# A change to a kernel

A Trainium2 kernel in raw Bass. Each change is traced through the code before it is run; then its result is given, and at the end why.

## The inputs

From the reference program:

~~~python
kernel_name = 'mk_seq_preln_d2_jaxref_r8_2b0eb3'
~~~

The reference program's inputs, by name, type and shape:

~~~text
L0_attn_x: float32 [4, 1024, 128]
L0_attn_ln1_g: float32 [128]
L0_attn_ln1_b: float32 [128]
L0_attn_Wq: float32 [128, 1024]
L0_attn_bq: float32 [1024]
L0_attn_Wk: float32 [128, 1024]
L0_attn_bk: float32 [1024]
L0_attn_Wv: float32 [128, 1024]
L0_attn_bv: float32 [1024]
L0_attn_Wg: float32 [128, 1024]
L0_attn_bg: float32 [1024]
L0_attn_decay_logit: float32 [16]
L0_attn_Wo: float32 [1024, 128]
L0_attn_bo: float32 [128]
L0_attn_ln2_g: float32 [128]
L0_attn_ln2_b: float32 [128]
L0_attn_W1: float32 [128, 512]
L0_attn_b1: float32 [512]
L0_attn_W2: float32 [512, 128]
L0_attn_b2: float32 [128]
L0_ffn_Wg: float32 [128, 16]
L0_ffn_bg: float32 [16]
L0_ffn_bias: float32 [16]
L0_ffn_W1: float32 [16, 128, 256]
L0_ffn_b1: float32 [16, 256]
L0_ffn_W2: float32 [16, 256, 128]
L0_ffn_b2: float32 [16, 128]
L1_attn_Wq: float32 [128, 128]
L1_attn_bq: float32 [128]
L1_attn_Wk: float32 [128, 128]
L1_attn_bk: float32 [128]
L1_attn_Wv: float32 [128, 128]
L1_attn_bv: float32 [128]
L1_attn_Wo: float32 [128, 128]
L1_attn_bo: float32 [128]
L1_ffn_Wq: float32 [128, 128]
L1_ffn_bq: float32 [128]
L1_ffn_Wk: float32 [128, 128]
L1_ffn_bk: float32 [128]
L1_ffn_Wv: float32 [128, 128]
L1_ffn_bv: float32 [128]
L1_ffn_Wo: float32 [128, 128]
L1_ffn_bo: float32 [128]
L1_ffn_Wg: float32 [128, 8]
L1_ffn_bg: float32 [8]
L1_ffn_W1: float32 [8, 128, 512]
L1_ffn_b1: float32 [8, 512]
L1_ffn_W2: float32 [8, 512, 128]
L1_ffn_b2: float32 [8, 128]
L1_ffn_g1: float32 [128]
L1_ffn_be1: float32 [128]
L1_ffn_g2: float32 [128]
L1_ffn_be2: float32 [128]
~~~

## The kernel

This version passes the check below. Parts that the changes do not touch are left out, as marked.

~~~python
import numpy as np
import concourse.bass as bass
from concourse import mybir
from contextlib import ExitStack, contextmanager
F32 = mybir.dt.float32
F32R = mybir.dt.float32r
U32 = mybir.dt.uint32
ALU = mybir.AluOpType
ACT = mybir.ActivationFunctionType
AX = mybir.AxisListType
B, L, D = 4, 1024, 128
P = 128
NT = L // P
HALF = 512
NH = L // HALF
TPH = HALF // P
# ... lines 17 to 19 left out
GH = 4
NG = HEADS // GH
GR = GH * DH
VW = 32
# ... lines 24 to 27 left out
                ("att0_bq", 1), ("att0_bk", 1), ("att0_bqr", 1), ("att0_bkr", 1),
                ("att1_bq", 1), ("att1_bk", 1), ("att1_bqr", 1), ("att1_bkr", 1), ("head_mask", GH)):
    COLS[name] = (at, at + n)
    at += n
NCOLS = at
ROWS = {name: i for i, name in enumerate(("bo", "b2", "att0_bv", "att0_bo", "att1_bv", "att1_bo",
# ... lines 34 to 42 stand in the diff
@contextmanager
def stage(nc, *names):
    with ExitStack() as ctx:
        sems = [ctx.enter_context(nc.semaphore(n)) for n in names]
        with nc.Block() as block:
            yield (block, *sems)
        for s in sems:
            nc.gpsimd.sem_clear(s)
        nc.all_engine_barrier()
def chain(eng, sem):
    done = [0]
    def link(ins):
        done[0] += 1
# ... lines 56 to 64 stand in the diff
            for i in range(NT):
                last = dve.bn_stats(t["stats"][:, i, :], src[:, i, :])
            link(last)
            for i in range(NT):
                last = dve.bn_aggr(t["mv"][:, i, :], t["stats"][:, i, :])
            link(last)
            dve.tensor_scalar(t["var"][:, :], t["mv"][:, :, 1], EPS, None, ALU.add).then_inc(var_ready, 1)
            dve.wait_ge(std_ready, 1)
# ... lines 73 to 77 left out
            for i in range(NT):
                last = dve.tensor_scalar(dst[:, i, :], src[:, i, :], t["mv"][:, i, 0:1], t["rstd"][:, i:i + 1],
                                         ALU.subtract, ALU.mult)
                if row_gain is None:
                    last.then_inc(tile_ready, 1)
            if row_gain is not None:
# ... lines 84 to 93 stand in the diff
            act.activation(t["std"][:, :], t["var"][:, :], ACT.Sqrt).then_inc(std_ready, 1)
            if dst_t is None:
                return
            for h in range(NH):
                act.wait_ge(turned, TPH * (h + 1))
                out, bank = dst_t[:, h * HALF:(h + 1) * HALF], t["psum"][:, h, :]
                if gain is None:
                    act.activation(out, bank, ACT.Copy)
                else:
                    act.activation(out, bank, ACT.Identity, scale=gain, bias=shift)
        @block.tensor
        def _(pe):
            if dst_t is None:
                return
            for i in range(NT):
                pe.wait_ge(tile_ready, i + 1)
                pe.transpose(t["psum"][:, i // TPH, (i % TPH) * P:(i % TPH + 1) * P], dst[:, i, :],
                             t["ident"][:, :]).then_inc(turned, 1)
def recurrence(nc, t, w):
    units = [(c, h) for c in range(CH) for h in range(NH)]
    NB, LAG, BANKS = 3, 2, 6
    psum, col, y_t = t["psum"], t["col"], t["y_t"]
    with stage(nc, "proj_done", "act_used", "dve_used", "scanned", "gated", "out_done", "x_added") as \
            (block, proj_done, act_used, dve_used, scanned, gated, out_done, x_added):
        @block.tensor
        def _(pe):
# ... lines 120 to 128 left out
            def output(u):
                c, h = units[u]
                pe.wait_ge(gated, u + 1)
                for i in range(TPH):
                    last = pe.matmul(psum[:, BANKS + h, i * P:(i + 1) * P], t["gated"][:, u % NB, i * P:(i + 1) * P],
# ... lines 134 to 143 left out
        def _(act):
            for u, (c, h) in enumerate(units):
                act.wait_ge(proj_done, 4 * u + 1)
                if u >= 2:
                    act.wait_ge(dve_used, 2 * (u - 2) + 1)
                act.activation(t["v"][:, u % 2, :], psum[:, 4 * u % BANKS, :], ACT.Identity,
                               bias=col("bv", c)).then_inc(act_used, 1)
                act.wait_ge(proj_done, 4 * u + 3)
                if u >= 2:
                    act.wait_ge(dve_used, 2 * (u - 2) + 2)
                act.activation(t["g"][:, u % 2, :], psum[:, (4 * u + 2) % BANKS, :], ACT.Sigmoid,
                               bias=col("bg", c)).then_inc(act_used, 1)
# ... lines 156 to 181 left out
        def _(pool):
            pool.tensor_tensor(t["x2"][:, :, :], t["xn"][:, :, :], t["row"]("bo"), ALU.add).then_inc(x_added, 1)
            for u in range(len(units)):
                pool.wait_ge(scanned, u + 1)
                pool.wait_ge(dve_used, 2 * u + 2)
                if u >= NB:
                    pool.wait_ge(out_done, u - NB + 1)
                pool.tensor_tensor(t["gated"][:, u % NB, :], t["state"][:, u % 2, :], t["qg"][:, u % 2, :],
                                   ALU.mult).then_inc(gated, 1)
def feed_forward(nc, t, w):
    psum, col = t["psum"], t["col"]
    with stage(nc, "hidden", "gelued", "out_done", "x_step") as (block, hidden, gelued, out_done, x_step):
        @block.tensor
        def _(pe):
# ... lines 196 to 202 left out
            for i in range(NT):
                for f in range(FF):
                    last = pe.matmul(psum[:, 6 + i // TPH, (i % TPH) * P:(i % TPH + 1) * P],
# ... lines 206 to 209 left out
        def _(act):
            for n in range(FF * NH):
                f, h = n // NH, n % NH
                act.wait_ge(hidden, n + 1)
                act.activation(t["ffh"][:, f, h * HALF:(h + 1) * HALF], psum[:, n % 6, :], ACT.Gelu,
                               bias=col("b1", f)).then_inc(gelued, 1)
        @block.gpsimd
        def _(pool):
            link = chain(pool, x_step)
            link(pool.tensor_tensor(t["x"](), t["x"](), t["x2"][:, :, :], ALU.add))
            link(pool.tensor_tensor(t["x"](), t["x"](), t["row"]("b2"), ALU.add))
        @block.vector
        def _(dve):
            dve.wait_ge(x_step, 2)
            for h in range(NH):
                dve.wait_ge(out_done, TPH * (h + 1))
                s = slice(h * TPH, (h + 1) * TPH)
                dve.tensor_tensor(t["x"](h * TPH, TPH), psum[:, 6 + h, :].rearrange("p (a d) -> p a d", d=D),
                                  t["x"](h * TPH, TPH), ALU.add)
def pick_two(dve, link, t, layer, E, to_exp, exped):
    lg, mx, ix, sel, wt, tmp = (t[k] for k in ("lg", "mx8", "ix8", "sel", "wt", "tmp2"))
# ... lines 231 to 238 left out
    for i in range(B * NT):
        last = dve.max(mx[:, i, :], lg[:, i, :])
    link(last)
    for i in range(B * NT):
        last = dve.max_index(ix[:, i, :], mx[:, i, :], lg[:, i, :])
# ... lines 244 to 255 left out
def route(nc, t, layer, E, tiles):
    psum, T, TE = t["psum"], B * NT, B * NT * E
    lg, sel, oh0, oh1, both, pos, cnt, upto = (t[k] for k in ("lg", "sel", "oh0", "oh1", "both", "pos", "cnt", "upto"))
    per, end, base = t["per"], t["end"], t["base"]
    L3 = [P, T, E]
    iota = t["iota"]
    with stage(nc, "step", "to_exp", "exped", "both_ready", "counted") as \
            (block, step, to_exp, exped, both_ready, counted):
        @block.scalar
        def _(act):
            act.wait_ge(to_exp, 1)
            if layer:
                act.activation(lg[:, :, :], lg[:, :, :], ACT.Exp).then_inc(exped, 1)
            else:
                act.activation(t["tmp2"][:, :, 1], t["tmp2"][:, :, 0], ACT.Exp).then_inc(exped, 1)
        @block.tensor
        def _(pe):
            pe.wait_ge(both_ready, 1)
            both_flat = both[:, :, :].rearrange("p t e -> p (t e)")
            pe.matmul(psum[:, 0, 0:TE], t["before"][:, :], both_flat, start=True, stop=True)
            pe.matmul(psum[:, 1, 0:TE], t["ones"][:, :], both_flat, start=True, stop=True).then_inc(counted, 1)
        @block.vector
        def _(dve):
# ... lines 279 to 284 left out
            dve.sem_inc(both_ready, 1)
            dve.wait_ge(counted, 1)
            link(dve.tensor_copy(cnt[:, :, :], psum[:, 1, 0:TE].rearrange("p (t e) -> p e t", e=E)))
            link(dve.tensor_tensor_scan(upto[:, :, :].rearrange("p e t -> p (e t)"), t["keep"][:, 0:TE],
                                        cnt[:, :, :].rearrange("p e t -> p (e t)"), 0.0, ALU.mult, ALU.add))
# ... lines 290 to 293 left out
            link(dve.tensor_tensor_scan(end[:, 0:E], t["ones"][:, 0:E], per[:, 0:E], 0.0, ALU.mult, ALU.add))
            link(dve.tensor_tensor(base[:, 0:E], end[:, 0:E], per[:, 0:E], ALU.subtract))
            link(dve.tensor_scalar(base[:, 0:E], base[:, 0:E], float(P), None, ALU.mult))
            link(dve.tensor_tensor(pos[:, :, :], psum[:, 0, 0:TE].rearrange("p (t e) -> p t e", e=E),
                                   cnt[:, :, :].rearrange("p e t -> p t e"), ALU.add))
            link(dve.tensor_tensor(pos[:, :, :], pos[:, :, :], base[:, 0:E].unsqueeze(1).to_broadcast(L3), ALU.add))
            dve.tensor_tensor(oh0[:, :, :], oh0[:, :, :], pos[:, :, :], ALU.mult)
# ... lines 301 to 361 stand in the diff
            def up(i):
                pe.wait_ge(x_ready, i + 1)
                pe.wait_ge(staged, i + 1)
                if i >= 2:
                    pe.wait_ge(activated, F * (i - 1))
                for f in range(F):
                    last = pe.matmul(psum[:, 2 + i % 2, f * P:(f + 1) * P],
                                     t["stage"][:, i % NST, W1 + f * P:W1 + (f + 1) * P], t["x_t"][:, i % 2, :],
                                     start=True, stop=True)
                last.then_inc(hidden, 1)
            def down(i):
                pe.wait_ge(activated, F * (i + 1))
                if i >= 2:
                    pe.wait_ge(y_ready, i - 1)
                for f in range(F):
                    last = pe.matmul(psum[:, 4 + i % 2, 0:P], t["hid"][:, i % 2, f, :],
                                     t["stage"][:, i % NST, W2 + f * P:W2 + (f + 1) * P],
                                     start=(f == 0), stop=(f == F - 1))
                last.then_inc(y_done, 1)
# ... lines 381 to 388 left out
        def _(act):
            for i in range(KT):
                act.wait_ge(hidden, i + 1)
                if i >= 2:
                    act.wait_ge(y_done, i - 1)
                for f in range(F):
                    act.activation(t["hid"][:, i % 2, f, :], psum[:, 2 + i % 2, f * P:(f + 1) * P], func,
                                   bias=t["stage"][:, i % NST, B1 + f:B1 + f + 1]).then_inc(activated, 1)
        @block.vector
        def _(dve):
            def x_copy(i):
                dve.wait_ge(turned, i + 1)
                if i >= 2:
                    dve.wait_ge(hidden, i - 1)
                dve.tensor_copy(t["x_t"][:, i % 2, :], psum[:, i % 2, 0:P]).then_inc(x_ready, 1)
# ... lines 404 to 435 stand in the diff
            for i in range(NT):
# ... lines 437 to 445 stand in the diff
                last = pe.matmul(t["psum"][:, 0, i * E:(i + 1) * E], t["y_t"][:, i * P:(i + 1) * P],
                                 w.gate[layer][:, 0:E], start=True, stop=True)
            last.then_inc(done, 1)
        @block.vector
        def _(dve):
            v = t["lg"][:, bass.ds(b * NT, NT), :]
            dve.wait_ge(done, 1)
            dve.tensor_tensor(v, t["psum"][:, 0, 0:NT * E].rearrange("p (t e) -> p t e", e=E),
                              t["grow"](f"moe{layer}_bg", E), ALU.add).then_inc(step, 1)
# ... lines 455 to 476 stand in the diff
                sp.wait_ge(low, NH * (k + 1))
                sp.dma_start(t["parts"][bass.ds(b, 1), 2 * k + 1, :, :], a[lo][:, :].bitcast(F32)).then_inc(stored, 16)
            sp.wait_ge(stored, 64)
        @block.tensor
        def _(pe):
            for n, (k, h) in enumerate(jobs):
                if n >= 2:
                    pe.wait_ge(rot_used, n - 1)
                for i, m in enumerate(((wq, wqr), (wk, wkr))[k]):
                    pe.matmul(psum[:, 2 * (n % 2) + i, :], m, t["y_t"][:, h * HALF:(h + 1) * HALF],
                              start=True, stop=True).then_inc(proj_done, 1)
            for i in range(NT):
                last = pe.matmul(psum[:, 4 + i // TPH, (i % TPH) * P:(i % TPH + 1) * P], t["y_t"][:, i * P:(i + 1) * P],
                                 wv, start=True, stop=True)
                if i % TPH == TPH - 1:
                    last.then_inc(v_done, 1)
        @block.vector
        def _(dve):
            def take_low(n):
                k, h = jobs[n]
                s = slice(h * HALF, (h + 1) * HALF)
                hi, lo = ((a["qh"], a["ql"]), (a["kh"], a["kl"]))[k]
# ... lines 499 to 501 left out
            for n, (k, h) in enumerate(jobs):
                s = slice(h * HALF, (h + 1) * HALF)
                name = "qk"[k]
                dve.wait_ge(proj_done, 2 * n + 1)
                if n >= 2:
                    dve.wait_ge(summed, n - 1)
                    dve.wait_ge(low, n - 1)
                dve.scalar_tensor_tensor(a["ra"][:, n % 2, :], psum[:, 2 * (n % 2), :], col(f"att{layer}_b{name}"),
                                         t["cos"][:, s], ALU.add, ALU.mult).then_inc(rot_a, 1)
                dve.wait_ge(proj_done, 2 * n + 2)
                dve.scalar_tensor_tensor(a["rb"][:, n % 2, :], psum[:, 2 * (n % 2) + 1, :],
                                         col(f"att{layer}_b{name}r"), t["sin"][:, s],
                                         ALU.add, ALU.mult).then_inc(rot_used, 1)
                dve.wait_ge(rot_a, n + 1)
                dve.wait_ge(rot_used, n + 1)
                dve.tensor_tensor(a["rot"][:, n % 2, :], a["ra"][:, n % 2, :], a["rb"][:, n % 2, :],
                                  ALU.add).then_inc(summed, 1)
                if n:
                    take_low(n - 1)
            take_low(len(jobs) - 1)
            for h in range(NH):
                dve.wait_ge(v_done, h + 1)
                bias = t["rows"][:, ROWS[f"att{layer}_bv"]:ROWS[f"att{layer}_bv"] + 1, :].to_broadcast([P, TPH, D])
                dve.tensor_tensor(t["v_all"][:, bass.ds(b * NT + h * TPH, TPH), :],
# ... lines 526 to 532 stand in the diff
        def _(act):
            for n, (k, h) in enumerate(jobs):
                s = slice(h * HALF, (h + 1) * HALF)
                act.wait_ge(summed, n + 1)
                act.activation((a["qh"], a["kh"])[k][:, s], a["rot"][:, n % 2, :], ACT.Copy).then_inc(high, 1)
# ... lines 538 to 541 left out
M_BANK, NM = 3, 3
O_BANK = 6
def load_group(sp, t, a, b, g, place, sem):
    r = slice(g * GR, (g + 1) * GR)
    for i, (q, k) in enumerate(((0, 2), (0, 3), (1, 2))):
        rows = slice(i * GR, (i + 1) * GR)
        sp.dma_start(a["qs"][rows, g, :].bitcast(F32), t["parts"][bass.ds(b, 1), q, r, :]).then_inc(sem, 16)
        sp.dma_start(a["kf"][rows, place, :].bitcast(F32), t["parts"][bass.ds(b, 1), k, r, :]).then_inc(sem, 16)
def mask_group(pool, t, a, g, place, masked):
    for j in range(GH):
        pool.tensor_scalar(a["kp"][:, g, j, :], a["kf"][:, place, :].bitcast(F32),
                           t["col"]("head_mask", j), 1.0, ALU.mult, ALU.mult).then_inc(masked, 1)
# ... lines 554 to 557 left out
def attention_start(nc, t, a):
    psum = t["psum"]
    with stage(nc, "loaded0", "loaded1", "loaded2", "cleared", "masked", "filled", "used") as \
            (block, loaded0, loaded1, loaded2, cleared, masked, filled, used):
        loaded = (loaded0, loaded1, loaded2)
        @block.sync
        def _(sp):
            for g in range(3):
                if g >= NKF:
                    sp.wait_ge(masked, GH * (g - NKF + 1))
                load_group(sp, t, a, 0, g, g % NKF, loaded[g])
        @block.gpsimd
        def _(pool):
            link = chain(pool, cleared)
            link(pool.memset(a["v"][:, :, :, DH:DH + 1], 1.0))
            link(pool.memset(a["v"][:, :, :, DH + 1:VW], 0.0))
            for n in range(NKF):
                link(pool.memset(a["kf"][3 * GR:P, n, :].bitcast(F32), 1.0))
            for g in range(NG):
                link(pool.memset(a["qs"][3 * GR:P, g, :].bitcast(F32), 0.0))
            for g in range(3):
                pool.wait_ge(loaded[g], 96)
                mask_group(pool, t, a, g, g % NKF, masked)
        @block.tensor
        def _(pe):
            pe.wait_ge(loaded[0], 96)
            pe.wait_ge(cleared, 2 + NKF + NG)
            for n in range(UN * NH):
                u, h = divmod(n, NH)
                if u % NT == 0 and h == 0:
                    pe.wait_ge(masked, u // NT + 1)
                if n >= NM:
                    pe.wait_ge(used, n - NM + 1)
                score_for_maximum(pe, a, psum[:, M_BANK + n % NM, :], 0, u, h).then_inc(filled, 1)
        @block.vector
        def _(dve):
            for n in range(UN * NH):
                dve.wait_ge(filled, n + 1)
                dve.tensor_reduce(a["mh"][:, n // NH, n % NH:n % NH + 1], psum[:, M_BANK + n % NM, :],
                                  AX.X, ALU.max).then_inc(used, 1)
            dve.wait_ge(used, UN * NH)
            dve.tensor_reduce(a["mx"][:, 0, :], a["mh"][:, :, :], AX.X, ALU.max)
def attention(nc, t, w, layer, a, b):
    psum = t["psum"]
# ... lines 602 to 614 left out
    with stage(nc, "loaded0", "loaded1", "loaded2", "loaded3", "cleared", "masked", "v_set", "filled", "used",
# ... lines 616 to 619 left out
        loaded = (loaded0, loaded1, loaded2, loaded3)
        ahead = [(b, NG - 1)] + [((b + 1) % B, g) for g in range(NG - 1)]
        @block.sync
        def _(sp):
            for m, (seq, g) in enumerate(ahead):
                if m:
                    sp.wait_ge(scored, NH * UN * m)
                if m >= NKF:
                    sp.wait_ge(masked, GH * (m - NKF + 1))
                load_group(sp, t, a, seq, g, m % NKF, loaded[m])
# ... lines 630 to 644 left out
        def _(pe):
            made = [0]
            def fill(kind, g, u, h):
# ... lines 648 to 664 left out
                else:
                    pe.wait_ge(out_copied, g + 1)
                    for i in range(TPH):
                        q = (h * TPH + i) * P
                        last = pe.transpose(bank[:, i * P:(i + 1) * P], a["o_raw"][:, q:q + P], t["ident"][:, :])
# ... lines 670 to 679 left out
            def weigh(k):
# ... lines 681 to 684 left out
                for j in range(GH):
                    slot = (GH * i + j) % NP
                    last = pe.matmul(psum[GR * j:GR * j + VW, O_BANK + h, :], a["v"][:, i, GH * g + j, :],
# ... lines 688 to 710 left out
            for i in range(NT):
                pe.wait_ge(o_copied, i // TPH + 1)
                last = pe.matmul(psum[:, M_BANK + i // TPH, (i % TPH) * P:(i % TPH + 1) * P], t["y_t"][:, i * P:(i + 1) * P],
# ... lines 714 to 777 left out
def build(nc, x_in, cols_in, rows_in, gates_in, ident_in, cos_in, sin_in, diag_in, w0_in, wo_in, w1_in, w2_in,
          att_in, gate_in, consts_in, moe0_in, moe1_in, out):
    with ExitStack() as ctx:
        names = {}
        def sb(name, shape, dt=F32, where=ctx):
            names[name] = names.get(name, 0) + 1
            return where.enter_context(nc.sbuf_tensor(f"{name}_{names[name]}", shape, dt))
        t = {}
        t["psum"] = ctx.enter_context(nc.psum_tensor("psum", [P, 8, HALF], F32))
# ... lines 787 to 789 left out
        t["y_t"] = sb("y_t", [P, L])
        cols, rows, gates = sb("cols", [P, NCOLS]), sb("rows", [P, len(ROWS), D]), sb("gates", [P, len(GATES), 16])
# ... lines 792 to 794 left out
        t["moe_loaded"] = ctx.enter_context(nc.semaphore("moe_loaded"))
        t["first_loaded"] = ctx.enter_context(nc.semaphore("first_loaded"))
# ... lines 797 to 801 left out
        t["col"] = lambda name, i=0: cols[:, COLS[name][0] + i:COLS[name][0] + i + 1]
        t["row"] = lambda name: rows[:, ROWS[name]:ROWS[name] + 1, :].to_broadcast([P, NT, D])
        t["grow"] = lambda name, E: gates[:, GATES[name]:GATES[name] + 1, 0:E].to_broadcast([P, NT, E])
        w = Weights()
        att = sb("att", [P, 2, 6, P])
# ... lines 807 to 819 stand in the diff
        with stage(nc, "loaded", "decayed") as (block, loaded, decayed):
            @block.sync
            def _(sp):
                n = 0
                for to, of in ((cols[:, :], cols_in), (rows[:, :, :], rows_in), (gates[:, :, :], gates_in),
                               (t["ident"][:, :], ident_in),
                               (t["neg_diag"][3 * GR:P, :, :], diag_in), (att[:, :, :, :], att_in),
                               (gate_w[:, :, :], gate_in), (x_all[:, :, :], x_v)):
                    sp.dma_start(to, of).then_inc(loaded, 16)
                    n += 16
                sp.wait_ge(loaded, n)
            @block.scalar
            def _(act):
                act.wait_ge(loaded, 16 * 8)
                lo, hi = COLS["decay"]
                act.activation(t["decay"][:, :], cols[:, lo:hi], ACT.Sigmoid)
        out_v = out.rearrange("b (i p) d -> b p i d", p=P)
        with ExitStack() as scope:
# ... lines 838 to 841 left out
            for name, n in (("v", 2), ("g", 2), ("kv", 2), ("state", 2), ("qg", 2), ("gated", 3)):
                t[name] = sb(name, [P, n, HALF], where=scope)
            t["ffh"] = sb("ffh", [P, FF, L], where=scope)
            loads = [(w0[:, i, :], w0_in[i]) for i in range(4)]
            loads += [(wo[:, :, :], wo_in), (w.w1[:, :], w1_in), (w.w2[:, :, :], w2_in)]
# ... lines 847 to 862 stand in the diff
                normalise(nc, t, t["xn"], t["x2"], t["y_t"], t["col"]("ln1_g"), t["col"]("ln1_b"))
                recurrence(nc, t, w)
                normalise(nc, t, t["x2"], t["xn"], t["y_t"], t["col"]("ln2_g"), t["col"]("ln2_b"))
                feed_forward(nc, t, w)
        def mixture(layer, E, F, func, rounds, KT, prepare):
            W, tiles, T = 2 * F * P + F + D, rounds * KT, B * NT
            with ExitStack() as scope:
                t["E"] = E
                t["ew"] = sb("ew", [P, E, W], where=scope)
                nc.sync.dma_start(t["ew"][:, :, :], (moe0_in, moe1_in)[layer]).then_inc(t["moe_loaded"], 16)
# ... lines 873 to 878 left out
                consts = sb("consts", [P, NCONSTS], where=scope)
                for name, (lo, hi) in CONSTS.items():
                    t[name] = consts[:, lo:hi]
                t["mx8"], t["ix8"] = sb("mx8", [P, T, 8], where=scope), sb("ix8", [P, T, 8], U32, where=scope)
                t["sel"], t["tmp2"] = sb("sel", [P, T, 2], where=scope), sb("tmp2", [P, T, 2], where=scope)
# ... lines 884 to 890 stand in the diff
                    t["x"], t["n_view"] = view(x_all, b), view(n_all, b)
                    prepare(b)
                    logits(nc, t, w, layer, b, E)
# ... lines 894 to 910 stand in the diff
            with ExitStack() as scope:
                a = {}
                t["v_all"] = sb("v_all", [P, B * NT, D], where=scope)
                target = (x_all, n_all)[layer]
                with ExitStack() as inner:
# ... lines 916 to 920 left out
                    with stage(nc, "loaded") as (block, loaded):
                        @block.sync
                        def _(sp):
                            sp.dma_start(t["cos"][:, :], cos_in).then_inc(loaded, 16)
                            sp.dma_start(t["sin"][:, :], sin_in).then_inc(loaded, 16)
                            sp.wait_ge(loaded, 32)
                    if layer == 0:
                        fetch_first(inner)
                    with nc.Fori(0, B) as b:
# ... lines 930 to 940 stand in the diff
                a["kp"] = sb("kp", [P, NG, GH, L], F32R, where=scope)
                a["p"] = sb("p", [P, NP, L], where=scope)
                a["o_raw"] = sb("o_raw", [P, L], where=scope)
                a["o"] = t["x2"]
                a["mh"] = sb("mh", [P, UN, NH], where=scope)
# ... lines 946 to 951 left out
        mixture(1, 8, 4, ACT.Gelu, 4, 18,
                lambda b: normalise(nc, t, t["n_view"](), t["xn"], t["y_t"],
                                    row_gain=t["row"]("g1"), row_shift=t["row"]("be1")))
        with ExitStack() as scope:
            fetch_first(scope)
            with nc.Fori(0, B) as b:
# ... lines 958 to 974 stand in the diff
    def swap(a):
        s = np.reshape(a, (*a.shape[:-1], HEADS, 2, DH // 2))
        return np.reshape(s[..., ::-1, :], a.shape)
    c = np.zeros((P, NCOLS), np.float32)
    r = np.arange(P)
# ... lines 980 to 992 left out
    rows = {"bo": "L0_attn_bo", "b2": "L0_attn_b2", "att0_bv": "L1_attn_bv", "att0_bo": "L1_attn_bo",
# ... lines 994 to 1002 left out
    diag[np.arange(GR), np.arange(GR) % NT, :] = -1.0
    att = []
    for wq, wk, wv, wo in ((i["L1_attn_Wq"].T, i["L1_attn_Wk"].T, i["L1_attn_Wv"].T, i["L1_attn_Wo"].T),
                           (i["L1_ffn_Wq"], i["L1_ffn_Wk"], i["L1_ffn_Wv"], i["L1_ffn_Wo"])):
        att.append(np.stack([wq, wk, swap(wq), swap(wk), wv, wo], 1))
# ... lines 1008 to 1016 stand in the diff
        e = w1.shape[0]
        return np.concatenate([
            w1.transpose(1, 0, 2), np.reshape(np.reshape(w2, (e, -1, P, D)).transpose(2, 0, 1, 3), (P, e, -1)),
            np.reshape(b1, (e, -1, P)).transpose(2, 0, 1), np.broadcast_to(b2[None], (P, e, D))], 2)
    arrays = {
# ... lines 1022 to 1040 left out
~~~

## The check

Each version is built for the chip and then run in the instruction-level simulator with its race detector on. The run must end, and the outputs must be finite and agree with the reference within bounds. A version can fail by a data race, a semaphore race, a deadlock, NaN or inf, wrong values, a read of memory that it has not written, or a refusal by the build. The simulator fills memory that was never written with NaN and refuses most reads of bytes that still belong to an earlier tile.

## Change 1, to the kernel above

~~~diff
--- before.py
+++ after.py
@@ -34,9 +34,11 @@
                                           "g1", "be1", "g2", "be2"))}
 GATES = {name: i for i, name in enumerate(("moe0_bg", "moe0_bias", "moe1_bg", "iota"))}
 FIRST_LOADS = 7
+PLACES = 6
 SLOT_TILES = 80
 CONSTS, at = {}, 0
-for name, n in (("iota", 80), ("iota128", B * NT), ("keep", 16 * B * NT), ("before", P), ("ones", P)):
+for name, n in (("iota", P), ("iota128", B * NT), ("keep", 16 * B * NT), ("before", P), ("ones", P),
+                ("place", 2 * B * NT), ("unfilled", SLOT_TILES)):
     CONSTS[name] = (at, at + n)
     at += n
 NCONSTS = at
@@ -56,9 +58,9 @@
         ins.then_inc(sem, 1)
         eng.wait_ge(sem, done[0])
     return link
-def normalise(nc, t, src, dst, dst_t=None, gain=None, shift=None, row_gain=None, row_shift=None, fetched=()):
-    with stage(nc, "dve_step", "var_ready", "std_ready", "tile_ready", "turned", "turned_used") as \
-            (block, dve_step, var_ready, std_ready, tile_ready, turned, turned_used):
+def normalise(nc, t, src, dst, dst_t=None, gain=None, shift=None, row_gain=None, row_shift=None, ahead=None):
+    with stage(nc, "dve_step", "var_ready", "std_ready", "tile_ready", "turned", "fetched") as \
+            (block, dve_step, var_ready, std_ready, tile_ready, turned, fetched):
         @block.vector
         def _(dve):
             link = chain(dve, dve_step)
@@ -84,10 +86,10 @@
                 link(last)
                 link(dve.tensor_tensor(dst[:, :, :], dst[:, :, :], row_gain, ALU.mult))
                 dve.tensor_tensor(dst[:, :, :], dst[:, :, :], row_shift, ALU.add).then_inc(tile_ready, NT)
-        if fetched:
-            @block.gpsimd
-            def _(pool):
-                fetch(pool, t, fetched)
+        if ahead is not None:
+            @block.sync
+            def _(sp):
+                fetch(sp, t, ahead, fetched)
         @block.scalar
         def _(act):
             act.wait_ge(var_ready, 1)
@@ -301,61 +303,101 @@
             link(dve.tensor_tensor(oh1[:, :, :], oh1[:, :, :], pos[:, :, :], ALU.mult))
             dve.tensor_reduce(sel[:, :, 0], oh0[:, :, :], AX.X, ALU.add)
             link(dve.tensor_reduce(sel[:, :, 1], oh1[:, :, :], AX.X, ALU.add))
-            dve.tensor_copy(t["slots"][:, :, :], sel[:, :, :])
             row = [1, tiles, E]
             link(dve.tensor_tensor(t["ended"][:, 0:tiles, :], iota[0:1, 0:tiles].unsqueeze(2).to_broadcast(row),
                                    end[0:1, 0:E].unsqueeze(1).to_broadcast(row), ALU.is_ge))
             link(dve.tensor_reduce(t["who"][:, 0:tiles], t["ended"][:, 0:tiles, :], AX.X, ALU.add))
             dve.tensor_scalar(t["expert_of"][:, 0:tiles], t["who"][:, 0:tiles], float(E - 1), None, ALU.min)
-def send(nc, t, rows):
-    with stage(nc, "unused") as (block, _s):
+def floor(dve, link, x, lowest):
+    link(dve.tensor_scalar(x, x, -lowest, None, ALU.add))
+    link(dve.tensor_scalar(x, x, float(3 * 2 ** 22), None, ALU.add))
+    link(dve.tensor_scalar(x, x, -float(3 * 2 ** 22), None, ALU.add))
+def invert(nc, t, tiles):
+    psum, T = t["psum"], B * NT
+    sel, hi, lo, NI, G = t["sel"], t["hi"], t["lo"], 4, 8
+    pairs = 2 * T
+    flat = lambda a: a[:, :, :].rearrange("p t k -> p (t k)")
+    with stage(nc, "step", "split", "lo_ready", "hi_ready", "used", "inverted") as \
+            (block, step, split, lo_ready, hi_ready, used, inverted):
+        @block.vector
+        def _(dve):
+            link = chain(dve, step)
+            link(dve.tensor_scalar(hi[:, :, :], sel[:, :, :], 1.0 / P, None, ALU.mult))
+            floor(dve, link, hi[:, :, :], 0.5 - 0.5 / P)
+            dve.sem_inc(split, 1)
+            link(dve.scalar_tensor_tensor(lo[:, :, :], hi[:, :, :], -float(P), sel[:, :, :], ALU.mult, ALU.add))
+            for c in range(pairs // G):
+                if c >= 2:
+                    dve.wait_ge(used, G * (c - 1))
+                dve.tensor_tensor(t["lo_hot"][:, c % 2, :, :], t["iota"][:, 0:P].unsqueeze(1).to_broadcast([P, G, P]),
+                                  flat(lo)[:, c * G:(c + 1) * G].unsqueeze(2).to_broadcast([P, G, P]),
+                                  ALU.is_equal).then_inc(lo_ready, 1)
+            dve.wait_ge(inverted, 1)
+            v, place, token = psum[:, 2, 0:tiles], t["place_f"][:, 0:tiles], t["token_f"][:, 0:tiles]
+            link(dve.tensor_scalar(token, v, -1.0, 0.0, ALU.add, ALU.max))
+            link(dve.tensor_scalar(token, token, 0.5, None, ALU.mult))
+            floor(dve, link, token, 0.25)
+            link(dve.tensor_scalar(place, v, 0.0, None, ALU.is_equal))
+            link(dve.tensor_tensor(place, place, t["unfilled"][:, 0:tiles], ALU.mult))
+            link(dve.tensor_tensor(place, place, v, ALU.add))
+            link(dve.tensor_scalar(place, place, -1.0, None, ALU.add))
+            dve.tensor_copy(t["token_of"][:, 0:tiles], token)
+            dve.tensor_copy(t["place_of"][:, 0:tiles], place)
         @block.gpsimd
         def _(pool):
-            pool.wait_ge(t["zeroed"], 16)
-            for i in range(B * NT):
-                for k in range(2):
-                    pool.indirect_dma_start(t["sent"], bass.IndirectOffsetOnAxis(ap=t["slots"][:, i, k:k + 1], axis=0),
-                                            rows[:, i, :], None).then_inc(t["rows_moved"], 16)
-                    t["moved"] += 16
-            pool.wait_ge(t["rows_moved"], t["moved"])
+            pool.wait_ge(split, 1)
+            for n in range(pairs):
+                if n >= NI:
+                    pool.wait_ge(used, n - NI + 1)
+                pool.tensor_scalar(t["hi_hot"][:, n % NI, 0:tiles], t["iota"][:, 0:tiles], flat(hi)[:, n:n + 1],
+                                   t["place"][:, n:n + 1], ALU.is_equal, ALU.mult).then_inc(hi_ready, 1)
+        @block.tensor
+        def _(pe):
+            for n in range(pairs):
+                if n % G == 0:
+                    pe.wait_ge(lo_ready, n // G + 1)
+                pe.wait_ge(hi_ready, n + 1)
+                last = pe.matmul(psum[:, 2, 0:tiles], t["lo_hot"][:, (n // G) % 2, n % G, :],
+                                 t["hi_hot"][:, n % NI, 0:tiles], start=(n == 0), stop=(n == pairs - 1))
+                last.then_inc(used, 1)
+            pe.wait_ge(used, pairs)
+            pe.sem_inc(inverted, 1)
 def expert_tiles(nc, t, it, KT, F, func):
     psum, W1, W2, B1 = t["psum"], 0, F * P, 2 * F * P
     B2 = B1 + F
-    NX, NST = 3, 3
-    with stage(nc, "loaded0", "loaded1", "loaded2", "staged", "turned", "x_ready", "hidden", "activated", "y_done",
-               "y_ready", "stored0", "stored1", "stored2") as \
-            (block, loaded0, loaded1, loaded2, staged, turned, x_ready, hidden, activated, y_done, y_ready,
-             stored0, stored1, stored2):
-        loaded, stored = (loaded0, loaded1, loaded2), (stored0, stored1, stored2)
-        def slots(dram, i):
-            return dram[bass.ds((it * KT + i) * P, P), :]
-        @block.sync
-        def _(sp):
-            def load(i):
+    NX, NST = PLACES, 3
+    with stage(nc, "indices", "staged", "turned", "x_ready", "hidden", "activated", "y_done", "y_ready") as \
+            (block, indices, staged, turned, x_ready, hidden, activated, y_done, y_ready):
+        def moved(sems, counts, i):
+            n = i % NX
+            turns = len(range(n, KT, NX))
+            return sems[n], it * (16 * turns) + (counts[n] + 16 * (i // NX + 1))
+        @block.gpsimd
+        def _(pool):
+            pool.tensor_copy(t["token_now"][:, 0:KT], t["token_of"][:, bass.ds(it * KT, KT)]).then_inc(indices, 1)
+            pool.tensor_copy(t["place_now"][:, 0:KT], t["place_of"][:, bass.ds(it * KT, KT)]).then_inc(indices, 1)
+            pool.wait_ge(indices, 2)
+            def gather(i):
                 if i >= NX:
-                    sp.wait_ge(turned, i - NX + 1)
-                sp.dma_start(t["x_in"][:, i % NX, :], slots(t["sent"], i)).then_inc(loaded[i % NX], 16)
+                    pool.wait_ge(turned, i - NX + 1)
+                pool.indirect_dma_start(t["x_in"][:, i % NX, :], None, t["n_rows"],
+                                        bass.IndirectOffsetOnAxis(ap=t["token_now"][:, i:i + 1], axis=0))\
+                    .then_inc(t["gathered"][i % NX], 16)
             for i in range(NX - 1):
-                load(i)
+                gather(i)
             for i in range(KT):
                 if i + NX - 1 < KT:
-                    load(i + NX - 1)
-                sp.wait_ge(y_ready, i + 1)
-                sp.dma_start(slots(t["answers"], i), t["y_out"][:, i % NX, :]).then_inc(stored[i % NX], 16)
-            for n in range(NX):
-                sp.wait_ge(stored[n], 16 * len(range(n, KT, NX)))
-        @block.gpsimd
-        def _(pool):
-            for i in range(KT):
-                e = pool.value_load(t["expert_of"][0:1, bass.ds(it * KT + i, 1)], min_val=0, max_val=t["E"] - 1)
-                if i >= NST:
-                    pool.wait_ge(y_ready, i - NST + 1)
-                pool.tensor_copy(t["stage"][:, i % NST, :], t["ew"][:, bass.ds(e, 1), :]
-                                 .rearrange("p a c -> p (a c)")).then_inc(staged, 1)
+                    gather(i + NX - 1)
+                pool.wait_ge(y_ready, i + 1)
+                pool.indirect_dma_start(t["answers"],
+                                        bass.IndirectOffsetOnAxis(ap=t["place_now"][:, i:i + 1], axis=0),
+                                        t["y_out"][:, i % NX, :], None).then_inc(t["scattered"][i % NX], 16)
+            for i in range(KT - NX, KT):
+                pool.wait_ge(*moved(t["scattered"], t["scatters"], i))
         @block.tensor
         def _(pe):
             def turn(i):
-                pe.wait_ge(loaded[i % NX], 16 * (i // NX + 1))
+                pe.wait_ge(*moved(t["gathered"], t["gathers"], i))
                 if i >= 2:
                     pe.wait_ge(x_ready, i - 1)
                 pe.transpose(psum[:, i % 2, 0:P], t["x_in"][:, i % NX, :], t["ident"][:, :]).then_inc(turned, 1)
@@ -404,32 +446,33 @@
             def y_copy(i):
                 dve.wait_ge(y_done, i + 1)
                 if i >= NX:
-                    dve.wait_ge(stored[i % NX], 16 * (i // NX))
+                    dve.wait_ge(*moved(t["scattered"], t["scatters"], i - NX))
                 dve.tensor_tensor(t["y_out"][:, i % NX, :], psum[:, 4 + i % 2, 0:P],
                                   t["stage"][:, i % NST, B2:B2 + P], ALU.add).then_inc(y_ready, 1)
+            def stage_weights(i):
+                e = dve.value_load(t["expert_of"][0:1, bass.ds(it * KT + i, 1)], min_val=0, max_val=t["E"] - 1)
+                if i >= NST:
+                    dve.wait_ge(y_ready, i - NST + 1)
+                dve.tensor_copy(t["stage"][:, i % NST, :], t["ew"][:, bass.ds(e, 1), :]
+                                .rearrange("p a c -> p (a c)")).then_inc(staged, 1)
+            stage_weights(0)
             for i in range(KT + 2):
                 if i < KT:
                     x_copy(i)
                 if i >= 2:
                     y_copy(i - 2)
-def fetch(pool, t, tiles):
-    for i in tiles:
-        for k in range(2):
-            pool.indirect_dma_start(t["back"][:, i, k, :], None, t["answers"],
-                                    bass.IndirectOffsetOnAxis(ap=t["now"][:, i, k:k + 1], axis=0))\
-                .then_inc(t["rows_back"], 16)
-def set_now(nc, t, b):
-    with stage(nc, "unused") as (block, _s):
-        @block.vector
-        def _(dve):
-            dve.tensor_copy(t["now"][:, :, :], t["slots"][:, bass.ds(b * NT, NT), :])
+                if i + 1 < KT:
+                    stage_weights(i + 1)
+def fetch(sp, t, b, sem):
+    sp.dma_start(t["back"][:, :, :, :], t["answers"][bass.ds(b * (2 * L), 2 * L), :]
+                 .rearrange("(i p k) d -> p i k d", p=P, k=2)).then_inc(sem, 16)
+    sp.wait_ge(sem, 16)
 def combine(nc, t, b, out, base):
     with stage(nc, "copied", "step") as (block, copied, step):
         @block.vector
         def _(dve):
             dve.tensor_copy(t["w_now"][:, :, :], t["wt"][:, bass.ds(b * NT, NT), :]).then_inc(copied, 1)
             dve.wait_ge(copied, 1)
-            dve.wait_ge(t["rows_back"], b * (32 * NT) + (t["fetched"] + 32 * NT))
             for i in range(NT):
                 dve.scalar_tensor_tensor(t["mixed"][:, i, :], t["back"][:, i, 0, :], t["w_now"][:, i, 0:1],
                                          base(i, 1).rearrange("p a d -> p (a d)"), ALU.mult, ALU.add).then_inc(step, 1)
@@ -437,9 +480,13 @@
                 dve.wait_ge(step, i + 1)
                 dve.scalar_tensor_tensor(out(i, 1).rearrange("p a d -> p (a d)"), t["back"][:, i, 1, :],
                                          t["w_now"][:, i, 1:2], t["mixed"][:, i, :], ALU.mult, ALU.add)
-            dve.tensor_copy(t["now"][:, :, :], t["slots"][:, bass.ds(((b + 1) % B) * NT, NT), :])
 def logits(nc, t, w, layer, b, E):
-    with stage(nc, "done", "step") as (block, done, step):
+    with stage(nc, "done", "step", "stored") as (block, done, step, stored):
+        @block.sync
+        def _(sp):
+            sp.dma_start(t["n_rows"][bass.ds(b * L, L), :].rearrange("(i p) d -> p i d", p=P),
+                         t["xn"][:, :, :]).then_inc(stored, 16)
+            sp.wait_ge(stored, 16)
         @block.tensor
         def _(pe):
             for i in range(NT):
@@ -455,22 +502,25 @@
             if layer == 0:
                 dve.wait_ge(step, 1)
                 dve.tensor_tensor(v, v, t["grow"]("moe0_bias", E), ALU.add)
-        @block.gpsimd
-        def _(pool):
-            pool.tensor_copy(t["n_view"](), t["xn"][:, :, :])
+        if layer == 1:
+            @block.gpsimd
+            def _(pool):
+                pool.tensor_copy(t["n_view"](), t["xn"][:, :, :])
 def add_to_x(nc, t, what):
     with stage(nc, "unused") as (block, _s):
         @block.vector
         def _(dve):
             dve.tensor_tensor(t["x"](), t["x"](), what[:, :, :], ALU.add)
-def attention_inputs(nc, t, w, layer, a, b, fetched=()):
+def attention_inputs(nc, t, w, layer, a, b):
     psum, col = t["psum"], t["col"]
     wq, wk, wqr, wkr, wv, wo = w.att[layer]
     jobs = [(k, h) for k in range(2) for h in range(NH)]
-    with stage(nc, "proj_done", "rot_used", "summed", "high", "low", "v_done", "stored", "rot_a") as \
-            (block, proj_done, rot_used, summed, high, low, v_done, stored, rot_a):
+    with stage(nc, "proj_done", "rot_used", "summed", "high", "low", "v_done", "stored", "rot_a", "fetched") as \
+            (block, proj_done, rot_used, summed, high, low, v_done, stored, rot_a, fetched):
         @block.sync
         def _(sp):
+            if layer == 0:
+                fetch(sp, t, (b + 1) % B, fetched)
             for k, (hi, lo) in enumerate((("qh", "ql"), ("kh", "kl"))):
                 sp.wait_ge(high, NH * (k + 1))
                 sp.dma_start(t["parts"][bass.ds(b, 1), 2 * k, :, :], a[hi][:, :].bitcast(F32)).then_inc(stored, 16)
@@ -526,7 +576,6 @@
                                   psum[:, 4 + h, :].rearrange("p (i d) -> p i d", d=D), bias, ALU.add)
         @block.gpsimd
         def _(pool):
-            fetch(pool, t, fetched)
             pool.tensor_tensor(t["sum"](), (t["x"]() if layer == 0 else t["xn"][:, :, :]),
                                t["row"](f"att{layer}_bo"), ALU.add)
         @block.scalar
@@ -807,13 +856,12 @@
         w.att = [[att[:, i, k, :] for k in range(6)] for i in range(2)]
         gate_w = sb("gate_w", [P, 2, 16])
         w.gate = [gate_w[:, i, :] for i in range(2)]
-        t["slots"], t["wt"] = sb("slots", [P, B * NT, 2], U32), sb("wt", [P, B * NT, 2])
-        t["now"], t["w_now"] = sb("now", [P, NT, 2], U32), sb("w_now", [P, NT, 2])
-        t["sent"] = nc.dram_tensor("sent", [SLOT_TILES * P, D], F32).ap()
-        t["answers"] = nc.dram_tensor("answers", [SLOT_TILES * P, D], F32).ap()
-        t["zeroed"], t["rows_moved"], t["rows_back"] = (ctx.enter_context(nc.semaphore(n))
-                                                        for n in ("zeroed", "rows_moved", "rows_back"))
-        t["moved"], t["fetched"] = 0, 0
+        t["wt"], t["w_now"] = sb("wt", [P, B * NT, 2]), sb("w_now", [P, NT, 2])
+        t["n_rows"] = nc.dram_tensor("n_rows", [B * L, D], F32).ap()
+        t["answers"] = nc.dram_tensor("answers", [2 * B * L + SLOT_TILES * P, D], F32).ap()
+        t["gathered"], t["scattered"] = ([ctx.enter_context(nc.semaphore(f"{n}{i}")) for i in range(PLACES)]
+                                         for n in ("gathered", "scattered"))
+        t["gathers"], t["scatters"] = [0] * PLACES, [0] * PLACES
         def view(tiles, b):
             return lambda i=0, n=NT: tiles[:, bass.ds(b * NT + i, n), :]
         x_v = x_in.rearrange("b (i p) d -> p (b i) d", p=P)
@@ -847,16 +895,6 @@
             assert len(loads) == FIRST_LOADS
             for to, of in loads:
                 nc.sync.dma_start(to, of).then_inc(t["first_loaded"], 16)
-            zero = sb("zero", [P, 1, D], where=scope)
-            with stage(nc, "cleared") as (block, cleared):
-                @block.vector
-                def _(dve):
-                    dve.memset(zero[:, :, :], 0.0).then_inc(cleared, 1)
-                @block.sync
-                def _(sp):
-                    sp.wait_ge(cleared, 1)
-                    sp.dma_start(t["sent"].rearrange("(i p) d -> p i d", p=P),
-                                 zero[:, :, :].to_broadcast([P, SLOT_TILES, D])).then_inc(t["zeroed"], 16)
             with nc.Fori(0, B) as b:
                 t["x"] = view(x_all, b)
                 normalise(nc, t, t["x"](), t["xn"])
@@ -884,7 +922,16 @@
                 t["ended"], t["who"] = sb("ended", [1, tiles, E], where=scope), sb("who", [1, tiles], where=scope)
                 t["expert_of"] = sb("expert_of", [1, tiles], U32, where=scope)
                 t["stage"] = sb("stage", [P, 3, W], where=scope)
-                t["x_in"], t["y_out"] = sb("x_in", [P, 3, D], where=scope), sb("y_out", [P, 3, D], where=scope)
+                t["hi"], t["lo"] = sb("hi", [P, T, 2], where=scope), sb("lo", [P, T, 2], where=scope)
+                t["lo_hot"], t["hi_hot"] = sb("lo_hot", [P, 2, 8, P], where=scope), sb("hi_hot", [P, 4, tiles], where=scope)
+                for name in ("place_f", "token_f"):
+                    t[name] = sb(name, [P, tiles], where=scope)
+                for name in ("place_of", "token_of"):
+                    t[name] = sb(name, [P, tiles], U32, where=scope)
+                for name in ("place_now", "token_now"):
+                    t[name] = sb(name, [P, KT], U32, where=scope)
+                for name in ("x_in", "y_out"):
+                    t[name] = sb(name, [P, PLACES, D], where=scope)
                 t["x_t"], t["hid"] = sb("x_t", [P, 2, P], where=scope), sb("hid", [P, 2, F, P], where=scope)
                 nc.sync.dma_start(consts[:, :], consts_in).then_inc(t["moe_loaded"], 16)
                 with nc.Fori(0, B) as b:
@@ -894,17 +941,19 @@
                 for eng in (nc.vector, nc.tensor, nc.gpsimd):
                     eng.wait_ge(t["moe_loaded"], 32 * (layer + 1))
                 route(nc, t, layer, E, tiles)
-                send(nc, t, n_all)
+                invert(nc, t, tiles)
                 with nc.Fori(0, rounds) as it:
                     expert_tiles(nc, t, it, KT, F, func)
+                for n in range(PLACES):
+                    for counts in (t["gathers"], t["scatters"]):
+                        counts[n] += 16 * rounds * len(range(n, KT, PLACES))
         def fetch_first(scope):
             t["back"] = sb("back", [P, NT, 2, D], where=scope)
             t["mixed"] = sb("mixed", [P, NT, D], where=scope)
-            set_now(nc, t, 0)
-            with stage(nc, "unused") as (block, _s):
-                @block.gpsimd
-                def _(pool):
-                    fetch(pool, t, range(NT))
+            with stage(nc, "fetched") as (block, fetched):
+                @block.sync
+                def _(sp):
+                    fetch(sp, t, 0, fetched)
         n_all = sb("n_all", [P, B * NT, D])
         mixture(0, 16, 2, ACT.Relu, 5, 16, lambda b: normalise(nc, t, t["x"](), t["xn"], t["y_t"]))
         for layer in range(2):
@@ -930,11 +979,8 @@
                         t["x"], t["sum"] = view(x_all, b), view(target, b)
                         if layer == 0:
                             combine(nc, t, b, t["x"], t["x"])
-                        near, far = (range(0, 4), range(4, NT)) if layer == 0 else ((), ())
-                        normalise(nc, t, t["x"](), t["xn"], t["y_t"], fetched=near)
-                        attention_inputs(nc, t, w, layer, a, b, fetched=far)
-                    if layer == 0:
-                        t["fetched"] += (B + 1) * 32 * NT
+                        normalise(nc, t, t["x"](), t["xn"], t["y_t"])
+                        attention_inputs(nc, t, w, layer, a, b)
                 a["v"] = sb("v_ext", [P, NT, HEADS, VW], where=scope)
                 a["qs"] = sb("qs", [P, NG, L], F32R, where=scope)
                 a["kf"] = sb("kf", [P, NKF, L], F32R, where=scope)
@@ -958,17 +1004,13 @@
                 t["x"] = view(x_all, b)
                 combine(nc, t, b, lambda i, n: t["xn"][:, i:i + n, :], view(n_all, b))
                 normalise(nc, t, t["xn"], t["x2"], row_gain=t["row"]("g2"), row_shift=t["row"]("be2"),
-                          fetched=range(NT))
+                          ahead=(b + 1) % B)
                 add_to_x(nc, t, t["x2"])
                 with stage(nc, "stored") as (block, stored):
                     @block.sync
                     def _(sp):
                         sp.dma_start(out_v[bass.ds(b, 1), :, :, :], t["x"]()).then_inc(stored, 16)
                         sp.wait_ge(stored, 16)
-            with stage(nc, "unused") as (block, _s):
-                @block.vector
-                def _(dve):
-                    dve.wait_ge(t["rows_back"], t["fetched"] + (B + 1) * 32 * NT)
 def layout(i):
     def cols(a):
         return np.reshape(a, (-1, P)).T
@@ -1008,9 +1050,12 @@
     gate_w = np.zeros((P, 2, 16), np.float32)
     gate_w[:, 0, :], gate_w[:, 1, 0:8] = i["L0_ffn_Wg"], i["L1_ffn_Wg"]
     consts = np.zeros((P, NCONSTS), np.float32)
-    for name, value in (("iota", np.arange(80)), ("iota128", P * np.arange(B * NT)),
+    for name, value in (("iota", np.arange(P)), ("iota128", P * np.arange(B * NT)),
                         ("keep", np.arange(16 * B * NT) % (B * NT) != 0), ("before", r[:, None] < r[None, :]),
-                        ("ones", np.ones(P))):
+                        ("ones", np.ones(P)),
+                        ("place", 1 + (2 * P * np.arange(B * NT)[:, None] + 2 * r[:, None, None]
+                                       + np.arange(2)).reshape(P, -1)),
+                        ("unfilled", 1 + 2 * B * L + P * np.arange(SLOT_TILES) + r[:, None])):
         consts[:, CONSTS[name][0]:CONSTS[name][1]] = value
     def expert_weights(name):
         w1, w2, b1, b2 = (i[name + n] for n in ("W1", "W2", "b1", "b2"))
~~~

### Trace

1. The diff, hunk by hunk.
 - Constants: `PLACES = 6`; `iota` grows to 128 columns; `place` (64 columns) and `unfilled` (80 columns) are new.
 - `normalise`: a pool `fetch` becomes a sync `fetch` with a stage semaphore `fetched`; `turned_used` goes.
 - `route`: the copy into `slots` goes. `send` is replaced by `invert` (PSUM bank 2, `hi`, `lo`, `lo_hot`, `hi_hot`, `token_of`, `place_of`).
 - `expert_tiles`: indirect gather from `n_rows` and indirect scatter to `answers`, six places, lasting semaphores `gathered*` and `scattered*`; weight staging moves from Pool to DVE.
 - `fetch`, `combine`, `logits`, `attention_inputs`: a plain load of `answers` into `back`, and a store of `xn` to `n_rows`.
 - `build`: new tensors; the zero fill, `set_now` and the `rows_back` waits go. `layout`: the new constants.

2. `invert`, the split. For sel = 128h + l, `hi` = h + l/128, less 0.49609375. At l = 0 this is h - 0.496; at l = 127 it is h + 0.496. Adding 3·2^22 lands where the fp32 spacing is 1, so it rounds to h, and the subtraction returns h. Every step goes through `link`, so same-engine reads are held by a wait. `lo` = sel - 128·hi is exact.

3. `invert`, the rings. There are 64 pairs in 8 chunks. DVE chunk 2 waits `used` ≥ 8, after all matmuls on chunk 0; chunk 7 waits 48, which ends chunk 5, the last owner of slot 1. Pool at n = 4 waits `used` ≥ 1; at n = 63 it waits 60, that is, matmul 59 on slot 3. PE at n = 8 waits `lo_ready` ≥ 2 and `hi_ready` ≥ 9. Could Pool read `hi` early? It waits `split`, raised after the last linked write. No cycle: DVE's chunk c needs only matmuls of chunk c-2.

4. `invert`, the sum. One group, start at n = 0, stop at n = 63, tiles ≤ 80 columns of bank 2, with no second group in that bank. Each (lo, hi) slot belongs to one pair, so a cell holds that pair's `place` value (at most 8192), or 0. DVE reads after `inverted`, which PE raises after `used` ≥ 64. The Trainium skill says increments attached to the engine instruction fire at completion, so the bank is finished when read. Pool touches only SBUF here.

5. Decoding. A filled slot has v - 1 = 256t + 2p + k. Halved it is 128t + p + k/2; less 0.25 and rounded gives 128t + p. An empty slot gives token 0, and place = `unfilled` - 1 = 8192 + 128·tile + r. The largest is 8192 + 10239 = 18431, inside `answers` with 8192 + 10240 rows. Host shapes: (32,1) + (128,1,1) + (2) gives (128,32,2), reshaped to (128,64), in the order of `flat`. Scatter indices are unique within every DMA.

6. Row mapping. `logits` stores `xn` to row b·L + i·P + p, the token number decoded above, and waits `stored` ≥ 16 before the stage ends. `fetch` reads row b·2L + 256i + 2p + k, the `place` number. All 8192 such rows are written if every pair has a slot, a capacity that the earlier code needed too and the hunk does not alter. Empty slots now compute token 0's row, finite, so the removed zero fill leaves no unwritten read.

7. Semaphore counts in `moved`. With KT = 16 and NX = 6, places 0 to 3 have 3 turns a round and places 4 and 5 have 2. Round 0, i = 15: n = 3, wait 48. Round 1, i = 3: 48 + 16 = 64, the fourth gather on that place. Place 4 in round 4, i = 10: 4·32 + 32 = 160 = 5·32. Afterwards `counts` adds 16·5·3 = 240 or 16·5·2 = 160, which is where layer 1 (KT = 18, 3 turns each) starts. The lists are separate objects and are updated after the loop body is traced.

8. Can two DMAs share one semaphore in flight? Gather i waits `turned` ≥ i - 5, so transpose i - 6 is done, and that transpose had waited its gather's full count. Scatter i follows `y_ready` i + 1, and `y_copy(i)` waited for scatter i - 6. One in flight per place: the skill's mixed-count hazard cannot arise. The last six waits on Pool drain all scatters before `place_now` is rewritten.

9. Do concurrent scatters into `answers` race? Rows are distinct, and the removed `send` also kept many scatters into one tensor unordered while passing. Gathers read `n_rows`, never `answers`. Index copies are closed by `pool.wait_ge(indices, 2)`.

10. Staging on DVE. Program order: stage(0); x(0), stage(1); x(1), stage(2); x(2), y(0), stage(3). stage(3) waits `y_ready` ≥ 1, raised by y(0) just ahead. At i = 14, stage(15) waits 13, reached by y(12). y(0) needs down(0), which needs staged ≥ 1, already raised. PE's loop order is left out. Yet when DVE reaches y(i-2) it has issued x(i) and staged tile i, so PE may run through up(i) first without blocking; up(i+1) ahead of down(i-2) would have blocked on `x_copy` before the change too.

11. Hazards on `stage`. Overwriting slot i % 3 waits `y_ready` ≥ i - 2, after `y_copy(i-3)`, whose `y_done` lies after PE's and ACT's reads. `y_copy(i)` reads bytes written by the same engine; `staged` → PE up → ACT → `y_done` orders them. DVE waits `moe_loaded`, so `ew` is present.

12. Pool against DVE: gather(i + 5) needs `turned` ≥ i, satisfied once `y_ready` ≥ i held. `y_copy(6)` needs scatter 0, which Pool issues after `y_ready` ≥ 1. No cycle.

13. `back`. `combine` ends its stage before the next `fetch` starts; each `fetch` waits its own semaphore before the barrier. That replaces the removed `rows_back` wait. `fetch_first` covers b = 0.

14. `n_all`. Layer 0 no longer copies into it; layer 1 attention writes it as `target`, and layer 1 `logits` still copies. No printed layer 0 read loses its writer.

15. Space and builder. The mixture scope gains 8 KiB for `lo_hot`, 1.25 KiB for `hi_hot`, 3 KiB for places and little else; its largest tensor, `ew`, is 41 KiB. What remains is builder behaviour: DVE now takes up to 18 `value_load`s plus register-valued waits, PE up to 18 such waits. Register-valued waits on DVE and `value_load` on Pool had precedent; the register budget is not printed.

16. Weighing. No fault follows from the printed lines. The riskiest new access is the scatter from `y_out` with reused places, closed by `dve.wait_ge(*moved(t["scattered"], t["scatters"], i - NX))`. A pass is expected, with registers and the unseen PE loop as residual risk.

Verdict before the run: it passes the check (chance of passing: 80 in 100).

### Result

The version passed the check.

## Why change 1 passed

A near version produced NaN or inf:

~~~text
NonfiniteError: answers has 4096 nan elements, 1.5625%
~~~

From that version to this one:

~~~diff
--- before.py
+++ after.py
@@ -311,6 +311,6 @@
 def floor(dve, link, x, lowest):
     link(dve.tensor_scalar(x, x, -lowest, None, ALU.add))
-    link(dve.tensor_scalar(x, x, float(2 ** 23), None, ALU.add))
-    link(dve.tensor_scalar(x, x, -float(2 ** 23), None, ALU.add))
+    link(dve.tensor_scalar(x, x, float(3 * 2 ** 22), None, ALU.add))
+    link(dve.tensor_scalar(x, x, -float(3 * 2 ** 22), None, ALU.add))
 def invert(nc, t, tiles):
     psum, T = t["psum"], B * NT
~~~

The near version differs only in the rounding in `floor`. For slots 0 to 127, `hi` before rounding is l/128 - 0.49609375, which is negative for small l. Adding `float(3 * 2 ** 22)` keeps the sum inside [2^23, 2^24), where fp32 spacing is 1, even below the constant. The sum therefore rounds to an integer and the subtraction returns 0.

With `float(2 ** 23)` a negative x takes the sum below 2^23, where the spacing is 0.5. For l = 0 to 31, x runs from -0.496 to -0.254 and comes back as -0.5; at l = 32, x is -0.246 and returns 0. A `hi` of -0.5 equals no `iota` value, so `hi_hot` is all zero for those pairs. Their 32 slots look empty, take an `unfilled` place, and their own rows of `answers` are never written.

The message fits: 32 rows of 128 are 4096 elements, and 1.5625% of the 2048 × 128 elements of one `fetch` is 4096. The NaN is the simulator's fill for unwritten memory, likely met at a `fetch` of `answers`; the message does not name the instruction. The deciding rule is fp32 spacing, worked from the code's constants; the Trainium skill gives VectorE compute as fp32. No chip run is shown.

The trace in hindsight. The forecast was right. Step 2 decided it: it placed the sum where the spacing is 1 and tried l = 0, though it did not say that x is negative at h = 0 or that this is the delicate case. Step 16 named the reuse of `y_out` places as the riskiest access instead.

One number is false. Step 15: "its largest tensor, `ew`, is 41 KiB"; 16 × 642 × 4 is 41088 bytes, 40.125 KiB. Nothing hangs on it.

Step 10 leaned on the left-out PE loop, and step 15 left the register budget open. The result settles both for the build and the simulator. Step 6's condition that every pair has a slot is met on the test's inputs.

To carry over. When a change rounds by adding and subtracting a large constant, test the smallest, negative operand: with 2^23 the sum drops to a spacing of 0.5, while 3·2^22 leaves room on both sides.
